# A change to a kernel

A Trainium2 kernel in Tile. Each change is traced through the code before it is run; then its result is given, and at the end why.

## The inputs

From the reference program:

~~~python
kernel_name = 'mk_flamingo_gated_d4_seqx_r8_aca9c9'
~~~

The reference program's inputs, by name, type and shape:

~~~text
x: float32 [16, 128, 128]
ctx_768: float32 [16, 77, 96]
g_xattn: float32 [4]
g_ffn: float32 [4]
L0_xattn_wq: float32 [128, 128]
L0_xattn_bq: float32 [128]
L0_xattn_wk: float32 [96, 128]
L0_xattn_bk: float32 [128]
L0_xattn_wv: float32 [96, 128]
L0_xattn_bv: float32 [128]
L0_xattn_wo: float32 [128, 128]
L0_xattn_bo: float32 [128]
L0_ffn_uzman_embeddings: float32 [8, 128]
L0_ffn_W1: float32 [8, 128, 512]
L0_ffn_b1: float32 [8, 512]
L0_ffn_W2: float32 [8, 512, 128]
L0_ffn_b2: float32 [8, 128]
L0_ffn_onbellek_durumu: float32 [8]
L1_xattn_Wq: float32 [128, 1024]
L1_xattn_Wk: float32 [96, 1024]
L1_xattn_Wv: float32 [96, 1024]
L1_xattn_Wo: float32 [1024, 128]
L1_xattn_bo: float32 [128]
L1_ffn_gate_w: float32 [128, 8]
L1_ffn_gate_b: float32 [8]
L1_ffn_expert_w: float32 [8, 128, 128]
L1_ffn_expert_b: float32 [8, 128]
L2_xattn_Wq: float32 [128, 128]
L2_xattn_bq: float32 [128]
L2_xattn_Wk: float32 [96, 128]
L2_xattn_bk: float32 [128]
L2_xattn_Wv: float32 [96, 128]
L2_xattn_bv: float32 [128]
L2_ffn_rms_w: float32 [128]
L2_ffn_gate_w: float32 [8, 128]
L2_ffn_W1: float32 [8, 128, 512]
L2_ffn_b1: float32 [8, 512]
L2_ffn_W2: float32 [8, 512, 128]
L2_ffn_b2: float32 [8, 128]
L3_xattn_Wq: float32 [128, 128]
L3_xattn_bq: float32 [128]
L3_xattn_Wk: float32 [96, 128]
L3_xattn_bk: float32 [128]
L3_xattn_Wv: float32 [96, 128]
L3_xattn_bv: float32 [128]
L3_xattn_Wo: float32 [128, 128]
L3_xattn_bo: float32 [128]
L3_ffn_W_fc: float32 [512, 128]
L3_ffn_ln_w: float32 [512]
L3_ffn_ln_b: float32 [512]
L3_ffn_W_proj: float32 [128, 512]
~~~

## The kernel

This version passes the check below. Parts that the changes do not touch are left out, as marked.

~~~python
from bisect import insort
from contextlib import ExitStack
import numpy as np
import concourse.bass as bass
import concourse.tile as tile
from concourse import mybir
from concourse._compat import with_exitstack
from concourse.ap import dram_disjoint_views
from concourse.masks import make_identity, make_upper_triangular
F32 = mybir.dt.float32
I32 = mybir.dt.int32
AF = mybir.ActivationFunctionType
# ... lines 13 to 15 left out
P = 128
B, S, D = 16, 128, 128
SK, DC = 77, 96
KP = 112
GB = 4
NG = B // GB
GT = GB * S
# ... lines 23 to 29 stand in the diff
TMAX = 2 * NT - 1
WX = 2 * HID + NC + D
LN_EPS = 1e-5
RMS_EPS = 1e-6
_WIDTHS = [
# ... lines 35 to 37 left out
    ("full", NT - 1), ("first", NE), ("later", NE), ("nth", TMAX),
# ... lines 39 to 44 left out
def _split(side):
    out, inside = [], None
    for w in side.replace("(", " ( ").replace(")", " ) ").split():
# ... lines 48 to 52 left out
        elif inside is not None:
            inside.append(w)
        else:
            out.append([w])
    return out
class Tile_:
    def __init__(self, tag, shape, dtype, name, nth):
        self.tag, self.shape, self.dtype, self.name, self.nth = tag, tuple(shape), dtype, name, nth
        self.free = int(np.prod(shape[1:]))
        self.users, self.seen, self.real, self.slot = [], [], None, None
class View:
    def __init__(self, base, calls, at, p0, fixed=None):
        self.base, self.calls, self.at, self.p0, self.fixed = base, calls, at, p0, fixed
    @property
    def shape(self):
        return self.at.shape
    def __getitem__(self, key):
        key = key if isinstance(key, tuple) else (key,)
# ... lines 71 to 77 stand in the diff
        for names, n in zip(left, self.at.shape):
            free = [a for a in names if a not in known]
            rest = n // int(np.prod([known[a] for a in names if a in known]))
            for a in free:
                known[a] = rest
        names = [a for g in left for a in g]
        at = self.at.reshape([known[a] for a in names])
        at = at.transpose([names.index(a) for g in right for a in g])
        at = at.reshape([int(np.prod([known[a] for a in g])) for g in right])
        fixed = self.region() if self.base.tag == "dram" else None
        return View(self.base, [*self.calls, ("turn", pattern, sizes)], at, self.p0, fixed)
    def to_broadcast(self, shape):
        return View(self.base, [*self.calls, ("wide", shape)], np.broadcast_to(self.at, shape), self.p0)
    def region(self):
        if self.fixed is not None:
            return self.fixed
        got = np.zeros(self.base.free, np.uint8)
        got[self.at[0].ravel()] = 1
        return self.p0, self.p0 + self.at.shape[0], int.from_bytes(np.packbits(got).tobytes(), "big")
    def made(self):
        v = self.base.real
        for c in self.calls:
            if c[0] == "get":
                v = v[c[1]]
            elif c[0] == "turn":
                v = v.rearrange(c[1], **c[2])
            else:
                v = v.to_broadcast(c[1])
        return v
def _real(v):
    return v.made() if isinstance(v, View) else v
# ... lines 109 to 111 left out
class Op:
    def __init__(self, n, engines, us, after, order, size):
        self.n, self.engines, self.us, self.after, self.order = n, engines, us, after, order
# ... lines 115 to 120 stand in the diff
        self.nth, self.work, self.full = 0, 0.0, True
    def run(self, t, us, dense):
        while us > 1e-9:
            k = int(t / self.LONG)
            while self.nth < k:
                share = self.work / self.LONG
                self.full = share >= (self.FEW if self.full else self.MANY)
                self.nth, self.work = self.nth + 1, 0.0
            speed = 1.0 if self.full else 0.5
            part = min(us, max((k + 1) * self.LONG - t, 1e-6) * speed)
            us -= part
            t += part / speed
            self.work += part / speed * dense
        return t
class Program:
# ... lines 136 to 141 stand in the diff
        for e in ("tensor", "vector", "scalar", "gpsimd", "sync"):
            setattr(self, e, _Engine(self, e))
        self.either = _Engine(self, "vector", "scalar")
        self.spare = _Engine(self, "vector", "gpsimd")
    def tile(self, shape, dtype, tag, name=None, real=None):
        nth = self.count.get(tag, 0)
        self.count[tag] = nth + 1
        self.slots.setdefault(tag, 2 if tag[:2] in ("g_", "r_") and tag[-1] == "8" else 1)
        t = Tile_(tag, shape, dtype, name, nth)
        t.real = real
# ... lines 152 to 158 stand in the diff
            op.engines = engines
        else:
            op = Op(len(self.ops), engines, us, landing, len(self.ops) + self.shift, size)
# ... lines 162 to 168 stand in the diff
                t = v.base
                p0, p1, mask = v.region()
                kept = []
                for other, q0, q1, m, w, g in t.seen:
                    hit = p0 < q1 and q0 < p1 and mask & m
                    if hit and (w or is_write) and other is not op and (g is None or g != group):
                        op.deps.add(other.n)
                    if not (is_write and group is None and p0 <= q0 and q1 <= p1 and m & ~mask == 0):
                        kept.append((other, q0, q1, m, w, g))
                kept.append((op, p0, p1, mask, is_write, group))
                t.seen = kept
                if t.real is None and t not in op.tiles:
                    op.tiles.append(t)
                    t.users.append(op)
        return op
    class _Joined:
        def __init__(self, prog, us):
            self.prog, self.us = prog, us
        def __enter__(self):
            p = self.prog
            op = Op(len(p.ops), None, [0.0], 0.0, len(p.ops) + p.shift, 0)
            p.ops.append(op)
            p.joined = op
        def __exit__(self, *_):
            if self.us is not None:
                self.prog.joined.us = [self.us]
                self.prog.joined.dense = min(1.0, self.prog.joined.streamed / self.us)
            self.prog.joined = None
    def together(self, us=None):
        return self._Joined(self, us)
    def forward(self, order, ahead, bias, busy):
        ops = self.ops
        weigh = dict.fromkeys(("tensor", "scalar", "gpsimd", "sync"), 0.0)
        weigh["vector"] = busy
# ... lines 203 to 209 stand in the diff
            op.left = len(op.deps)
            for t in op.tiles:
                if t.users[0] is op:
                    t.slot, t.left = None, len(t.users)
        for n in order:
            for t in ops[n].tiles:
                if t.slot is None:
                    t.slot, t.nth = -1, len(unplaced.setdefault(t.tag, []))
                    unplaced[t.tag].append(t.nth)
        ready = set()
        def get_ready(op):
            op.when = []
            for e in op.engines:
                ends = [
                    x.end + (self.LAG[x.engine] if x.engine != e or x.after else 0.0)
                    for x in (ops[d] for d in op.deps)
                ]
                op.when.append(max(ends, default=0.0))
# ... lines 228 to 231 left out
        def place(op, keep):
            at, got, mine = 0.0, [], {}
            for t in op.tiles:
# ... lines 235 to 239 left out
                if len(frees) - len(k) <= (self.reserve.get(t.tag, 1) if older and keep else 0):
                    return None
                when, i = frees[len(k)]
                k.append(t.nth)
                at = max(at, when)
                got.append((t, i))
            return at, got
        while len(out) < len(ops):
            best = None
            for keep in (True, False):
                for n in ready:
                    op = ops[n]
# ... lines 252 to 257 stand in the diff
                            t += self.LOAD
                        cost = us * weigh[e] + bias * (op.pos - oldest)
                        if best is not None and (t + cost if keep else op.pos) > best[0][0]:
                            continue
                        if got is None:
                            got = place(op, keep)
                        if got is None:
                            break
                        if op.pos > oldest + ahead and got[1] and keep:
                            if not any(x.left == 1 and x.slot >= 0 for x in op.tiles):
                                break
                        t = max(t, got[0])
                        key = (t + cost, op.pos) if keep else (op.pos, t)
                        if best is None or key < best[0]:
                            best = (key, op, e, t, got[1], us)
                if best is not None:
                    break
            if best is None:
                return None
            _, op, e, t, got, us = best
            op.engine, op.start = e, t
            op.end = clock.run(t, us, op.dense) if e == "tensor" else t + us
            free[e] = op.end
            if e in op.port:
# ... lines 282 to 287 stand in the diff
            for tl, i in got:
                tl.slot = i
                spaces[tl.tag].remove(next(x for x in spaces[tl.tag] if x[1] == i))
                unplaced[tl.tag].remove(tl.nth)
            ready.discard(op.n)
            out.append(op.n)
            for m in self.back[op.n]:
                ops[m].left -= 1
                if not ops[m].left:
                    get_ready(ops[m])
            for tl in op.tiles:
                tl.left -= 1
                if not tl.left:
                    when = max(u.end + self.LAG[u.engine] for u in tl.users)
                    insort(spaces[tl.tag], (when, tl.slot))
            while oldest < len(ops) and ops[order[oldest]].end is not None:
                oldest += 1
        return max(op.end for op in ops)
    def backward(self):
        ops = self.ops
        free = dict.fromkeys(("tensor", "vector", "scalar", "gpsimd", "sync"), 0.0)
        left = [len(b) for b in self.back]
# ... lines 310 to 312 left out
        for _ in ops:
            n = min(ready, key=lambda n: (max(when[n], free[ops[n].engine]), -ops[n].end, -n))
            op = ops[n]
            us = op.us[op.engines.index(op.engine)]
# ... lines 317 to 326 left out
        return sorted(range(len(ops)), key=lambda n: (-ends[n], n))
# ... lines 328 to 334 left out
        for _ in range(rounds):
# ... lines 336 to 344 left out
        for op, (op.start, op.end, op.engine) in zip(ops, times):
# ... lines 346 to 348 left out
        return sorted(ops, key=lambda op: (op.start, op.n))
    def emit(self, pools):
        order = self.arrange()
        with self.tc.manual_schedule():
            for op in order:
                for t in (t for t in op.tiles if t.real is None):
                    t.real = pools(t.tag).tile(
                        list(t.shape), t.dtype, tag=f"{t.tag}_{t.slot}", name=t.name
                    )
                engine = getattr(self.nc, op.engine)
# ... lines 359 to 361 left out
def n_of(v):
    return int(np.prod(v.shape[1:]))
class _Engine:
    def __init__(self, prog, *names):
        self.prog, self.names = prog, names
    def __getattr__(self, what):
        def recorded(*args, group=None, covers=None, **kw):
            every = [*args, *kw.values()]
            outs = [kw["out"]] if "out" in kw else [args[0]]
            if kw.get("accum_out") is not None:
                outs.append(kw["accum_out"])
            offsets = [v.ap for v in every if isinstance(v, Rows)]
            views = [v for v in every if isinstance(v, View)] + [v for v in offsets]
            writes = [v for v in outs if isinstance(v, View)]
            reads = [v for v in views if not any(v is w for w in writes)]
            def call(engine):
                f = what
                if f == "copy_any":
                    f = "copy" if engine is self.prog.nc.scalar else "tensor_copy"
                done = {
                    k: bass.IndirectOffsetOnAxis(ap=_real(v.ap), axis=0) if isinstance(v, Rows) else _real(v)
                    for k, v in kw.items()
                }
                getattr(engine, f)(*(_real(a) for a in args), **done)
            if covers is not None:
# ... lines 387 to 396 stand in the diff
                if e == "gpsimd" and "dma" not in what
                or e == "vector" and two and all(v.base.tag not in ("sc", "bank") for v in views)
# ... lines 399 to 405 stand in the diff
        if "dma" in what:
            src = kw.get("in_", args[1] if len(args) > 1 else None)
# ... lines 408 to 414 stand in the diff
            return 2 * max(0.112, 0.00084 * n_of(kw["rhs"])), 0.0, 0
        n = max([n_of(v) for v in (out, *args[1:]) if hasattr(v, "shape")])
        if engine == "gpsimd":
            if ALU.pow in args:
                return 0.8 + 0.06 * n, 0.0, 0
            return (0.12 + n / 1200 if what == "memset" else 0.25 + n / 620), 0.0, 0
        if engine == "scalar":
# ... lines 422 to 427 stand in the diff
    ctx: ExitStack, tc: tile.TileContext, x, ctxa, ctx4, cols, rows, b2s, emb, wqo0, wkv0, wx0,
    wq1, wk1, wv1, wo1, we1, wq2, wkv2, wx2, wqo3, wkv3, wf3, out,
):
    whole = ctx.enter_context(tc.tile_pool(name="whole", bufs=1))
    psum = ctx.enter_context(tc.tile_pool(name="psum", bufs=1, space=PSUM))
    slots = {
        "sc": 2, "bank": 4, "large": 11, "middle": 15, "kk": 6, "at": 4, "v3": 9, "mv": 3,
# ... lines 435 to 437 left out
    reserve = {"sc": 1, "bank": 2, "large": 4, "middle": 5, "v3": 3, "kk": 2, "at": 2}
    nc = Program(tc.nc, tc, slots, reserve)
    class Tiles:
        def tile(self, shape, dtype=F32, tag=None, name=None):
            return nc.tile(shape, dtype, tag, name)
    sb = Tiles()
    def sc_tile(name):
        return sb.tile([P, 2, 512], F32, tag="sc", name=name)
    def tp_tile(name):
        return sb.tile([P, 4, P], F32, tag="bank", name=name)
    def mm_tile(name):
        return sb.tile([P, 512], F32, tag="bank", name=name)
    def evac(o, i):
        nc.either.copy_any(o, i)
    def load(name, src, tag=None):
        t = sb.tile(list(src.shape), F32, tag=tag or name, name=name)
        nc.sync.dma_start(t, src)
        return t
# ... lines 456 to 459 left out
    ctx_sb = load("ctx_sb", ctxa)
# ... lines 461 to 465 left out
        at, w = COLS[name]
        return cs[:, at + i : at + (w if n is None else i + n)]
    ident_ = whole.tile([P, P], F32, tag="ident", name="ident")
    make_identity(tc.nc, ident_)
    ident = nc.tile([P, P], F32, "ident", "ident", real=ident_)
# ... lines 471 to 486 left out
    own = sb.tile([P, 3, 4, 8], F32, tag="own", name="own")
# ... lines 488 to 506 left out
    def normalised(o, i, mv, rstd, off, b):
        m, r, k = mv[:, b, 0:1], rstd[:, b : b + 1], off[:, b : b + 1]
        def call(engine):
# ... lines 510 to 516 left out
        us = [0.21 + n / 960, 0.27 + n / 1210]
# ... lines 518 to 521 left out
        xn = sb.tile([P, GB, D], F32, tag="middle", name=f"xn_{name}")
# ... lines 523 to 525 left out
    def transposed(xn, name, scale=None):
        tp = tp_tile(f"xnT_ps_{name}")
# ... lines 528 to 530 left out
        xnT = sb.tile([P, GT], F32, tag="middle", name=f"xnT_{name}")
# ... lines 532 to 537 left out
    def ctx_of(g, b=None, k=DC + 1):
        if b is None:
            return ctx_sb[:k, g * GK : (g + 1) * GK]
        return ctx_sb[:k, (g * GB + b) * SK : (g * GB + b + 1) * SK]
# ... lines 542 to 544 left out
        q = sb.tile([P, GT], F32, tag="middle", name=f"q_{name}")
# ... lines 546 to 554 left out
        v = sb.tile([SK, GB * heads, dh + 1], F32, tag="middle", name=f"v_{name}")
# ... lines 556 to 558 left out
    def probabilities(scores, n, scale, name):
        shape = list(scores.shape)
        mx = sb.tile([P, 8], F32, tag="mx", name=f"mx_{name}")[:, :n]
        at = sb.tile([P, 8, SK], F32, tag="at", name=f"at_{name}")[:, :n, :]
# ... lines 563 to 567 left out
        else:
            wide = mx_v[:, :, None].to_broadcast(shape)
        nc.vector.tensor_reduce(mx_v, scores, AX.X, ALU.max)
        nc.vector.tensor_tensor(at_v, scores, wide, ALU.subtract)
        nc.scalar.activation(at, at, AF.Exp, scale=scale)
        return at
    def keys_first(at, slots, name):
        tp = tp_tile(f"aT_ps_{name}")
        with nc.together():
            for i, s in enumerate(slots):
                nc.tensor.transpose(tp[:SK, i, :], at[:, s, :], ident)
        aT = sb.tile([SK, 4, P], F32, tag="middle", name=f"aT_{name}")
        evac(aT, tp[:SK])
        return aT
    def add_row(g, row):
        wide = bos[:, None, row * D : (row + 1) * D].to_broadcast([P, GB, D])
        nc.gpsimd.tensor_tensor(xs[g], xs[g], wide, ALU.add)
    def add_to(xv, y, t):
        nc.vector.scalar_tensor_tensor(xv, y, t, xv, ALU.mult, ALU.add)
    def narrow_values(g, wv, n):
# ... lines 588 to 607 stand in the diff
    def narrow_heads(layer, wqo, wkv, bq, row, t, groups):
        for g in groups:
            n = f"a{layer}_{g}"
            mm = mm_tile(f"k_ps_{n}")
            nc.tensor.matmul(mm[:, :GK], lhsT=wkv[: DC + 1, :D], rhs=ctx_of(g), start=True, stop=True)
            kr = sb.tile([P, GB, SK], F32, tag="middle", name=f"kr_{n}")
            evac(kr, mm[:, :GK].rearrange("p (b j) -> p b j", b=GB))
            kk = sb.tile([P, GB, 4, SK], F32, tag="kk", name=f"kk_{n}")
            shape = [P, GB, 4, SK]
            nc.gpsimd.tensor_tensor(
                kk,
                kr[:, :, None, :].to_broadcast(shape),
                col("hmask")[:, None, :, None].to_broadcast(shape),
                ALU.mult,
            )
            vbs = narrow_values(g, wkv[: DC + 1, D : 2 * D], n)
# ... lines 624 to 626 left out
            oT = sb.tile([P, GB, S], F32, tag="middle", name=f"oT_{n}")
            for b in range(GB):
                scs = [sc_tile(f"sc_{n}_{b}_{hf}") for hf in range(2)]
                for hf in range(2):
                    with nc.together(0.72):
                        for i in range(2):
                            r = 32 * (2 * hf + i)
                            nc.tensor.matmul(
                                scs[hf][:, i, :PK],
                                lhsT=q[r : r + 32, b * S : (b + 1) * S],
# ... lines 637 to 639 left out
                            )
                ats, chunks = [], []
                for hf in range(2):
# ... lines 643 to 672 stand in the diff
                                    lhsT=w[: a.shape[0]], rhs=a, start=(c == 0), stop=(c == 2),
                                )
                rs = sb.tile([P, S], F32, tag="rs", name=f"rs_{n}_{b}")
                nc.vector.reciprocal(rs, av[:, P : 2 * P])
                nc.vector.tensor_tensor(oT[:, b, :], av[:, :P], rs, ALU.mult)
            y = mm_tile(f"y_{n}")
            with nc.together():
                for b in range(GB):
                    nc.tensor.matmul(
                        y[:, b * D : (b + 1) * D], lhsT=oT[:, b, :], rhs=wqo[:, D : 2 * D],
# ... lines 683 to 695 stand in the diff
                    for par in range(2):
# ... lines 697 to 710 stand in the diff
            for i in range(4):
                kk = sb.tile([P, GB, 4, SK], F32, tag="kk", name=f"kk_{n}_{i}")
                for j in range(2):
                    sc = sc_tile(f"k_ps_{n}_{i}_{j}")
                    for k in range(2):
                        h = 4 * i + 2 * j + k
                        nc.tensor.matmul(
                            sc[:, k, :GK], lhsT=heads1_sb[:, h * P : (h + 1) * P],
                            rhs=ctx_of(g, k=DC), start=True, stop=True,
                        )
                    evac(
                        kk[:, :, 2 * j : 2 * j + 2, :].rearrange("p b h j -> p h b j"),
                        sc[:, :, :GK].rearrange("p h (b j) -> p h b j", b=GB),
                    )
                kks.append(kk)
# ... lines 726 to 740 stand in the diff
                    with nc.together():
                        for i in range(2):
                            nc.tensor.matmul(
                                sc[:, i, : 4 * SK], lhsT=xnT[:, b * S : (b + 1) * S],
                                rhs=kks[2 * hf + i][:, b].rearrange("p h j -> p (h j)"),
                                start=True, stop=True,
                            )
                    scores = sc[:, :, : 4 * SK].rearrange("p a (h j) -> p a h j", h=4)
                    at = probabilities(scores, 8, 64.0**-0.5, m)
                    rs = sb.tile([P, 8], F32, tag="rs1", name=f"rs_{m}")
                    nc.vector.tensor_reduce(rs, at, AX.X, ALU.add)
                    nc.vector.reciprocal(rs, rs)
# ... lines 753 to 778 stand in the diff
        for g in groups:
            n = f"a2_{g}"
            mm = mm_tile(f"k_ps_{n}")
            nc.tensor.matmul(mm[:, :GK], lhsT=wkv[: DC + 1, :D], rhs=ctx_of(g), start=True, stop=True)
            kk = sb.tile([P, GK], F32, tag="kk", name=f"kk_{n}")
            evac(kk, mm[:, :GK])
            v = v_proj(g, wkv[:, D : 2 * D], 1, n)
            xnT = transposed(layernorm(g, n), n)
            q = q_proj(xnT, wq, bq, n)
            sc = sc_tile(f"sc_{n}")[:, 0, :GK].rearrange("p (b j) -> p b j", b=GB)
            for b in range(GB):
                nc.tensor.matmul(
                    sc[:, b, :], lhsT=q[:, b * S : (b + 1) * S], rhs=kk[:, b * SK : (b + 1) * SK],
                    start=True, stop=True,
                )
            at = probabilities(sc, GB, 1.0, n)
            aT = keys_first(at, range(GB), n)
# ... lines 796 to 812 left out
        def make(self, shape, tag, name=""):
# ... lines 814 to 849 left out
    def route0(R, d, t):
# ... lines 851 to 857 left out
        sc = R.small("g_sc")
# ... lines 859 to 931 left out
    def add_expert_biases(g, w, b2, n):
        tp = tp_tile(f"wT_ps_{n}")
# ... lines 934 to 945 left out
        shape = [(NE + TMAX) * P, D]
        return nc.tile(shape, F32, "dram", name, real=tc.dram_tile(shape, F32, name=name))
# ... lines 948 to 978 left out
    def send(d, t):
# ... lines 980 to 985 left out
        at = mm_tile(f"place_ps_{n}")[:, : (NT + 1) * NE].rearrange("p (i e) -> p i e", e=NE)
# ... lines 987 to 1009 left out
        base = R.make([P, NE], "r_base")
# ... lines 1011 to 1018 left out
        nc.vector.tensor_tensor(row, row, col("first")[:, None, :].to_broadcast(R.e3), ALU.add)
        nc.vector.tensor_tensor(row, row, sel, ALU.mult)
        d.idx = sb.tile([P, 2, NT], I32, tag=f"r_idx{d.hf}", name=f"idx_{n}")
        last = R.per_token("r_last")
# ... lines 1023 to 1051 left out
        else:
            part = R.small("r_part")
# ... lines 1054 to 1058 left out
    def sorted_experts(ds, wx, act):
        layer = ds[0].layer
        scale = col("rms_w") if layer == 2 else None
        first = [[(d, e) for e in range(NE)] for d in ds]
        later = [[(d, NE + j) for j in range(d.more)] for d in ds]
        runs = [later[0][:NE], later[0][NE:], first[0], first[1], later[1][:NE], later[1][NE:]]
# ... lines 1065 to 1067 left out
        for i, (d, j) in enumerate(tiles_):
            if j < NE and d is ds[1]:
                of_tile.append(of_tile[i - NE])
            else:
                of_tile.append(len(order))
                order.append((d, j))
        columns = {}
        def load_columns(k):
            d, j = order[k]
            wt = sb.tile([P, WX], F32, tag="large", name=f"wx_{layer}_{k}")
            if j < NE:
                nc.sync.dma_start(wt, wx[j])
            else:
                at = d.owner[0:1, j - NE : j - NE + 1]
# ... lines 1082 to 1088 stand in the diff
            d, j = runs[c][0]
            k = len(runs[c])
            t = sb.tile([P, NE, D], F32, tag="large", name=f"rows_{layer}_{c}")
            nc.sync.dma_start(
                t[:, :k, :], d.rows[j * P : (j + k) * P].rearrange("(k p) d -> p k d", p=P)
            )
            rows_in.append(t)
            rows_T.append(sb.tile([P, NE, P], F32, tag="large", name=f"rowsT_{layer}_{c}"))
        quads = [(c, k) for c, r in enumerate(runs) for k in range(0, len(r), GB)]
        where = [
            (q, c, u) for q, (c, k) in enumerate(quads) for u in range(k, min(k + GB, len(runs[c])))
        ]
        def turn_rows(q):
# ... lines 1102 to 1105 left out
            tp = tp_tile(f"rT_ps_{layer}_{q}")
# ... lines 1107 to 1114 left out
        for i, (d, j) in enumerate(tiles_):
# ... lines 1116 to 1120 left out
            wt = columns[of_tile[i]]
            sc = mm_tile(f"h_ps_{layer}_{i}")
            h = sb.tile([P, HID], F32, tag="middle", name=f"h_{layer}_{i}")
# ... lines 1124 to 1157 left out
    def linear_experts(g, xnT, w, n):
        we = we1_sb.rearrange("p e f -> p (e f)")
        for i in range(GB):
            sc = sc_tile(f"y_{n}_{i}")
# ... lines 1162 to 1166 left out
            part = sb.tile([P, 4, D], F32, tag="middle", name=f"part_{n}_{i}")
# ... lines 1168 to 1175 left out
    def ternary():
# ... lines 1177 to 1190 left out
        for i in range(2):
            wv = wf3_sb[:, i * HID : (i + 1) * HID]
            neg = sb.tile([P, 2, GT], F32, tag="large", name=f"t_neg_{i}")[:, 0, :]
# ... lines 1194 to 1197 left out
    def ternary_ffn(g, t):
# ... lines 1199 to 1201 left out
        for i in range(2):
            sc = sc_tile(f"h_ps_{n}_{i}")
# ... lines 1204 to 1209 left out
            h = sb.tile([P, 2, HID], F32, tag="large", name=f"h_{n}_{i}")
# ... lines 1211 to 1214 left out
        for b in range(GB):
            h = hs[b]
            normalised(h, h, *stats, b)
            tp = tp_tile(f"hT_ps_{n}_{b}")
# ... lines 1219 to 1221 left out
            hT = sb.tile([P, NC, S], F32, tag="middle", name=f"hT_{n}_{b}")
# ... lines 1223 to 1242 left out
    def load_router():
# ... lines 1244 to 1257 left out
        nc.tensor.transpose(rp[:, NE : 2 * NE], emb_u, ident[:NE, :NE])
# ... lines 1259 to 1262 left out
    def room(tag):
        return psum if tag in ("sc", "bank") else whole
    zero = sb.tile([P, D], F32, tag="junk", name="zero")
    nc.gpsimd.memset(zero, 0.0)
    for t in sorted_x:
        k = t.shape[0] // P
        nc.gpsimd.dma_start(
            t.rearrange("(k p) d -> p k d", p=P), zero[:, None, :].to_broadcast([P, k, D])
        )
    a0 = (0, wqo0_sb, wkv0_sb, col("bq0"), 0, gate(0))
    narrow_heads(*a0, [0])
    route = load_router()
    b2_sb = load("b2_sb", b2s)
# ... lines 1276 to 1282 stand in the diff
        settle(d, 0)
        settle(d, 1)
        send(d, t)
    narrow_heads(*a0, [1])
# ... lines 1287 to 1298 stand in the diff
        w = route1(Route(n, GB), [xnT], gate(5))
        add_expert_biases(g, w, b2_sb, n)
        linear_experts(g, xnT, w, n)
    for g in range(NG):
        wide_heads(gate(1), [g])
        linear_ffn(g)
        one_head(wq2_sb, wkv2_sb, col("bq2"), gate(2), [g])
        if g % 2:
# ... lines 1307 to 1313 stand in the diff
        narrow_heads(3, wqo3_sb, wkv3_sb, col("bq3"), 2, gate(3), [g])
        ternary_ffn(g, gate(7))
    nc.emit(room)
def _wide(v):
    return np.broadcast_to(v[None, :], (P, v.shape[0]))
def _experts(w1, b1, w2, b2):
    w2 = w2.reshape(NE, NC, P, D).transpose(0, 2, 1, 3).reshape(NE, P, HID)
    b1 = b1.reshape(NE, NC, P).transpose(0, 2, 1)
    return np.concatenate([w1, w2, b1, np.broadcast_to(b2[:, None, :], (NE, P, D))], axis=2)
def _arrays(i):
    def under(w, b):
        return np.concatenate([w, b[None, :]], axis=0)
    def padded(a):
        return np.concatenate([a, np.zeros((KP - DC - 1, a.shape[1]), np.float32)], axis=0)
    def kv(p, k="Wk", v="Wv"):
        return padded(
            np.concatenate([under(i[p + k], i[p + "bk"]), under(i[p + v], i[p + "bv"])], axis=1)
        )
# ... lines 1332 to 1338 stand in the diff
        "bq0": i["L0_xattn_bq"][:, None],
        "bq2": i["L2_xattn_bq"][:, None],
        "bq3": i["L3_xattn_bq"][:, None],
        "rms_w": i["L2_ffn_rms_w"][:, None],
        "ln_w": i["L3_ffn_ln_w"].reshape(NC, P).T,
        "ln_b": i["L3_ffn_ln_b"].reshape(NC, P).T,
        "gate1": i["L1_ffn_gate_w"],
        "gate2": i["L2_ffn_gate_w"].T,
        "gate1_b": _wide(i["L1_ffn_gate_b"]),
        "cache": _wide(i["L0_ffn_onbellek_durumu"]),
        "hmask": heads.astype(np.float32),
        "tri": _wide(tri.astype(np.float32).reshape(-1)),
        "full": _wide(np.arange(1, NT, dtype=np.float32) * P),
        "first": _wide(np.arange(NE, dtype=np.float32) * P),
        "later": _wide((NE - 1 - np.arange(NE, dtype=np.float32)) * P),
        "nth": _wide(np.arange(TMAX, dtype=np.float32)),
        "pmask": (pair // SK == np.arange(4)).astype(np.float32).reshape(P, 12),
    }
    ctxT = i["ctx_768"].reshape(B * SK, DC).T
    ctxa = np.concatenate([ctxT, np.ones((1, B * SK), np.float32)], axis=0)
    ctx4 = np.broadcast_to(ctxa.reshape(DC + 1, B, 1, SK), (DC + 1, B, 4, SK)).reshape(DC + 1, -1)
# ... lines 1360 to 1366 stand in the diff
        "emb": i["L0_ffn_uzman_embeddings"],
        "wqo0": np.concatenate([i["L0_xattn_wq"], i["L0_xattn_wo"]], axis=1),
        "wkv0": kv("L0_xattn_", "wk", "wv"),
# ... lines 1370 to 1376 stand in the diff
        "wkv2": kv("L2_xattn_"),
        "wx2": _experts(*(i[f"L2_ffn_{k}"] for k in ("W1", "b1", "W2", "b2"))),
        "wqo3": np.concatenate([i["L3_xattn_Wq"], i["L3_xattn_Wo"]], axis=1),
        "wkv3": kv("L3_xattn_"),
        "wf3": np.concatenate(
            [
                i["L3_ffn_W_fc"].T,
                i["L3_ffn_W_proj"].T.reshape(NC, P, D).transpose(1, 0, 2).reshape(P, NC * D),
            ],
            axis=1,
        ),
    }
def kernel(**inputs):
# ... lines 1390 to 1392 left out
    arrays, args = {}, []
    for name, a in _arrays({k: np.asarray(v) for k, v in inputs.items()}).items():
# ... lines 1395 to 1403 left out
~~~

## The check

Each version is built for the chip and then run in the instruction-level simulator with its race detector on. The run must end, and the outputs must be finite and agree with the reference within bounds. A version can fail by a data race, a semaphore race, a deadlock, NaN or inf, wrong values, a read of memory that it has not written, or a refusal by the build. The simulator fills memory that was never written with NaN and refuses most reads of bytes that still belong to an earlier tile. Tile gives a tile its slot at its first write; tiles of one tag take their slots in the order in which the code first writes them, while other ready work may be reordered; a deadlock over slots is found when the kernel is built. The race detector takes semaphore waits and drains, with what follows from them, as order. Queue order serves between TensorE's matmuls and transposes, except in the row-tile case below; on another engine it does not order a compute instruction's write after an earlier compute instruction's read, whatever the distance. It also counts as data races, when nothing orders them, two engines on one PSUM bank and 32-partition quadrant, reads included; two matmuls from different row tiles of one tiling mode into one bank and quadrant; and two Pool instructions in which different Q7 cores both read or both write the same 16 partitions, the cores being counted from each operand's start partition. A wait on an engine's compute instruction covers its earlier compute instructions. Most reads of SBUF or PSUM bytes last written under another tensor's name are refused, padding included.

## Change 1, to the kernel above

~~~diff
--- before.py
+++ after.py
@@ -23,7 +23,7 @@
 GK = GB * SK
 NH = 16
 PK = 4 * SK
-CHUNKS = ((0, P), (P, P), (2 * P, PK - 2 * P))
+CH = 103
 NE, HID = 8, 512
 NC = HID // P
 NT = 2 * GB
@@ -71,7 +71,7 @@
         p0 = self.p0
         if isinstance(key[0], slice):
             p0 += key[0].indices(self.at.shape[0])[0]
-        return View(self.base, [*self.calls, ("get", key)], self.at[key], p0)
+        return View(self.base, [*self.calls, ("get", key)], self.at[key], p0, self.fixed)
     def rearrange(self, pattern, **sizes):
         left, right = (_split(s) for s in pattern.split("->"))
         known = dict(sizes)
@@ -115,6 +115,7 @@
         self.size, self.calls, self.deps, self.tiles = size, [], set(), []
         self.start = self.end = self.engine = None
         self.dense, self.streamed, self.port, self.table = 1.0, 0.0, (), None
+        self.mode, self.first_mode = None, None
 class _Clock:
     LONG, FEW, MANY = 3.413, 0.40, 0.78
     def __init__(self):
@@ -136,6 +137,7 @@
     LAG = {"tensor": 0.25, "vector": 0.08, "scalar": 0.08, "gpsimd": 0.1, "sync": 0.1}
     RATE = 290e3
     LOAD = 1.28
+    TURN = 0.092
     def __init__(self, nc, tc, slots, reserve):
         self.nc, self.tc, self.slots, self.reserve = nc, tc, slots, reserve
         self.ops, self.count, self.joined, self.shift = [], {}, None, 0
@@ -152,7 +154,7 @@
         at = np.broadcast_to(np.arange(t.free).reshape(1, *shape[1:]), shape)
         return View(t, [], at, 0)
     def record(self, engines, call, reads, writes, us, landing=0.0, group=None, size=0, streamed=0.0,
-               port=(), table=None):
+               port=(), table=None, mode=None):
         if self.joined is not None:
             op = self.joined
             op.us = us if op.engines is None else [a + b for a, b in zip(op.us, us)]
@@ -162,7 +164,9 @@
             self.ops.append(op)
         op.calls.append(call)
         op.streamed += streamed
-        op.port, op.table = port, table
+        op.port, op.table, op.mode = port, table, mode
+        if op.first_mode is None:
+            op.first_mode = mode
         op.dense = min(1.0, op.streamed / max(op.us[0], 1e-3))
         for views, is_write in ((reads, False), (writes, True)):
             for v in views:
@@ -203,7 +207,7 @@
         free = dict.fromkeys(("tensor", "vector", "scalar", "gpsimd", "sync"), 0.0)
         spaces = {tag: [(0.0, i) for i in range(n)] for tag, n in self.slots.items()}
         unplaced, out, wire, oldest = {}, [], 0.0, 0
-        clock, port, table = _Clock(), 0.0, 0
+        clock, port, table, mode = _Clock(), 0.0, 0, None
         for k, n in enumerate(order):
             op = ops[n]
             op.pos, op.end = k, None
@@ -252,6 +256,8 @@
                     got = None
                     for e, when, us in zip(op.engines, op.when, op.us):
                         t = max(free[e], when)
+                        if e == "tensor" and op.first_mode != mode:
+                            t = max(t, free[e] + self.TURN)
                         if e in op.port:
                             t = max(t, port)
                         if op.table not in (None, table):
@@ -282,6 +288,8 @@
                 port = op.end
             if op.table is not None:
                 table = op.table
+            if e == "tensor":
+                mode = op.mode
             if op.after:
                 wire = max(wire, op.end) + op.size / self.RATE
                 op.end = wire + op.after
@@ -387,10 +395,12 @@
                 writes.append(covers)
             costs = [self.cost(e, what, args, kw, outs[0]) for e in self.names]
             us = [c[0] for c in costs]
-            streamed = 0.0
+            streamed, mode = 0.0, None
             if self.names[0] == "tensor":
                 moved, passes = (args[2], 1) if what == "transpose" else (kw["rhs"], 2)
                 streamed = passes * n_of(moved) / 1200 * moved.shape[0] / 128
+                fixed = args[1] if what == "transpose" else kw["lhsT"]
+                mode = tuple(n if n <= 64 else P for n in (fixed.shape[0], n_of(fixed)))
             two = what[:6] in ("tensor", "scalar") and what not in ("tensor_reduce",)
             port = tuple(
                 e for e in self.names
@@ -399,7 +409,7 @@
             )
             table = TABLES.get(args[2]) if what == "activation" else None
             return self.prog.record(
-                self.names, call, reads, writes, us, costs[0][1], group, costs[0][2], streamed, port, table
+                self.names, call, reads, writes, us, costs[0][1], group, costs[0][2], streamed, port, table, mode
             )
         return recorded
     def cost(self, engine, what, args, kw, out):
@@ -408,7 +418,7 @@
             size = 4 * min(int(np.prod(v.shape)) for v in (out, src))
             if what == "indirect_dma_start":
                 return 1.27, 2.6, 65536
-            return (1.0 if engine == "gpsimd" else 0.08), 1.9, size
+            return (1.0 if engine == "gpsimd" else 0.08), 1.9 + min(1.4, size / 4e5), size
         if engine == "tensor":
             if what == "transpose":
                 return 0.109, 0.0, 0
@@ -422,6 +432,8 @@
             extra = 0.1 if isinstance(kw.get("bias"), View) else 0.0
             extra += 0.2 if kw.get("accum_out") is not None else 0.0
             return 0.17 + n / 1210 + extra, 0.0, 0
+        if what == "reciprocal":
+            return 0.13 + n / 155, 0.0, 0
         return 0.17 + n / 960 + (0.05 if what == "scalar_tensor_tensor" else 0.0), 0.0, 0
 @with_exitstack
 def tile_gated_blocks(
@@ -588,20 +600,20 @@
         got = []
         for b in range(GB):
             at = (g * GB + b) * PK
-            cx = sb.tile([KP, 3 * P], F32, tag="v3", name=f"cx_{n}_{b}")
-            nc.sync.dma_start(cx, ctx4[:, at : at + 3 * P])
+            cx = sb.tile([KP, 3 * CH], F32, tag="v3", name=f"cx_{n}_{b}")
+            nc.sync.dma_start(cx, ctx4[:, at : at + 3 * CH])
             vp = mm_tile(f"v_ps_{n}_{b}")[:, : 3 * D]
             with nc.together():
                 for c in range(3):
                     nc.tensor.matmul(
-                        vp[:, c * D : (c + 1) * D],
-                        lhsT=cx[: DC + 1, c * P : (c + 1) * P], rhs=wv,
+                        vp[:CH, c * D : (c + 1) * D],
+                        lhsT=cx[: DC + 1, c * CH : (c + 1) * CH], rhs=wv,
                         start=True, stop=True,
                     )
-            vr = sb.tile([P, 3, 4, 32], F32, tag="v3", name=f"vr_{n}_{b}")
-            evac(vr, vp.rearrange("p (c k d) -> p c k d", c=3, k=4))
-            vb = sb.tile([P, 3, 4, 32], F32, tag="v3", name=f"vb_{n}_{b}")
-            mask = own.rearrange("p c h d -> p c (h d)")[:, :, None, :].to_broadcast([P, 3, 4, 32])
+            vr = sb.tile([CH, 3, 4, 32], F32, tag="v3", name=f"vr_{n}_{b}")
+            evac(vr, vp[:CH].rearrange("p (c k d) -> p c k d", c=3, k=4))
+            vb = sb.tile([CH, 3, 4, 32], F32, tag="v3", name=f"vb_{n}_{b}")
+            mask = own[:CH].rearrange("p c h d -> p c (h d)")[:, :, None, :].to_broadcast([CH, 3, 4, 32])
             nc.gpsimd.tensor_tensor(vb, vr, mask, ALU.mult)
             got.append(vb)
         return got
@@ -643,30 +655,23 @@
                     scores = scs[hf][:, :, :PK].rearrange("p a (h j) -> p a h j", h=4)
                     at = probabilities(scores, 8, 8.0**-0.5, f"{n}_{b}_{hf}")
                     ats.append(at.rearrange("p r j -> p (r j)"))
-                for hf in range(2):
-                    tp = tp_tile(f"aT_ps_{n}_{b}_{hf}")
+                for c in range(3):
+                    m = min(CH, PK - c * CH)
+                    tp = tp_tile(f"aT_ps_{n}_{b}_{c}")
                     with nc.together():
-                        for i in range(4):
-                            at = PK * (i // 2) + P * (i % 2)
-                            nc.tensor.transpose(tp[:, i, :], ats[hf][:, at : at + P], ident)
-                    aT = sb.tile([P, 4, P], F32, tag="middle", name=f"aT_{n}_{b}_{hf}")
-                    evac(aT, tp)
-                    chunks += [[aT[:, 0, :], aT[:, 1, :]], [aT[:, 2, :], aT[:, 3, :]]]
-                last = CHUNKS[2][1]
-                tp = tp_tile(f"aTr_ps_{n}_{b}")
-                with nc.together():
-                    for k in range(4):
-                        at = PK * (k % 2) + 2 * P
-                        nc.tensor.transpose(tp[:last, k, :], ats[k // 2][:, at : at + last], ident)
-                aT = sb.tile([last, 4, P], F32, tag="middle", name=f"aTr_{n}_{b}")
-                evac(aT, tp[:last])
+                        for k in range(4):
+                            at = PK * (k % 2) + c * CH
+                            nc.tensor.transpose(tp[:m, k, :], ats[k // 2][:, at : at + m], ident)
+                    aT = sb.tile([m, 4, P], F32, tag="middle", name=f"aT_{n}_{b}_{c}")
+                    evac(aT, tp[:m])
+                    chunks.append(aT)
                 av = mm_tile(f"av_{n}_{b}")
                 ones_of = own.rearrange("p c h d -> p c (h d)")
-                with nc.together(1.4):
+                with nc.together(1.6):
                     for sums in range(2):
                         for c in range(3):
                             for k in range(4):
-                                a = (chunks[k] + [aT[:, k, :]])[c]
+                                a = chunks[c][:, k, :]
                                 w = ones_of[:, c, :] if sums else vbs[b][:, c, k, :]
                                 nc.tensor.matmul(
                                     av[32 * k : 32 * k + 32, sums * P : (sums + 1) * P],
@@ -683,13 +688,14 @@
                         start=True, stop=True,
                     )
             add_to(xs[g].rearrange("p b d -> p (b d)"), y, t)
-    def wide_weights():
-        wq = sb.tile([P, 8 * P], F32, tag="large", name="wq_1")
-        nc.sync.dma_start(wq, wq1)
-        wk = sb.tile([P, 8 * DC], F32, tag="large", name="wk_1")
-        nc.sync.dma_start(wk, wk1)
+    def fused(name, tag, left, right):
+        lt = sb.tile([P, 8 * DC], F32, tag="large", name=f"{name}_l")
+        nc.sync.dma_start(lt, left)
+        rt = sb.tile([P, 8 * P], F32, tag="large", name=f"{name}_r")
+        nc.sync.dma_start(rt.rearrange("p (c d) -> p c d", d=P), right)
+        got = sb.tile([DC, NH * P], F32, tag=tag, name=name)
         for i in range(2):
-            sc = sc_tile(f"wqk_ps_{i}")
+            sc = sc_tile(f"{name}_ps_{i}")
             for c in range(4):
                 at = 4 * i + c
                 with nc.together(0.3):
@@ -697,14 +703,40 @@
                         rows = slice(64 * par, 64 * par + 64)
                         nc.tensor.matmul(
                             sc[:DC, par, c * P : (c + 1) * P],
-                            lhsT=wk[rows, at * DC : (at + 1) * DC],
-                            rhs=wq[rows, at * P : (at + 1) * P], start=True, stop=True,
+                            lhsT=lt[rows, at * DC : (at + 1) * DC],
+                            rhs=rt[rows, at * P : (at + 1) * P], start=True, stop=True,
                         )
-            half_of = heads1_sb[:, 8 * i * P : 8 * (i + 1) * P]
-            half_of = half_of.rearrange("p (c k d) -> p c k d", k=2, d=P)
+            part = got[:, 8 * i * P : 8 * (i + 1) * P]
+            part = part.rearrange("p (c k d) -> p c k d", k=2, d=P)
             for par in range(2):
-                evac(half_of[:, :, par, :], sc[:DC, par].rearrange("p (c d) -> p c d", d=P))
+                evac(part[:, :, par, :], sc[:DC, par].rearrange("p (c d) -> p c d", d=P))
+        return got
+    shape_u = [2 * B, 8 * SK, D]
+    all_u = nc.tile(shape_u, F32, "dram", "all_u", real=tc.dram_tile(shape_u, F32, name="all_u"))
+    def half_of(b, i):
+        return all_u[2 * b + i : 2 * b + i + 1]
+    def send_values(wvo, c):
+        first, n = c * P, min(P, B * SK - c * P)
+        for i in range(2):
+            sc = sc_tile(f"u_ps_{c}_{i}")
+            for j in range(2):
+                nc.tensor.matmul(
+                    sc[:n, j, :], lhsT=ctx_sb[:DC, first : first + n],
+                    rhs=wvo[:, (2 * i + j) * 512 : (2 * i + j + 1) * 512], start=True, stop=True,
+                )
+            u = sb.tile([P, 8, D], F32, tag="large", name=f"u_{c}_{i}")
+            evac(u[:n], sc[:n].rearrange("p a (h d) -> p (a h) d", d=D))
+            at = first
+            while at < first + n:
+                b, k = divmod(at, SK)
+                m = min(SK - k, first + n - at)
+                nc.sync.dma_start(
+                    half_of(b, i).rearrange("o (h k) d -> (o k) h d", h=8)[k : k + m],
+                    u[at - first : at - first + m],
+                )
+                at += m
     def wide_heads(t, groups):
+        rest = 8 * SK - 4 * P
         for g in groups:
             n = f"a1_{g}"
             kks = []
@@ -726,15 +758,16 @@
             xnT = transposed(layernorm(g, n), n)
             add_row(g, 1)
             for b in range(GB):
-                v = sb.tile([SK, NH, 64], F32, tag="large", name=f"v_{n}_{b}")
-                sc = sc_tile(f"v_ps_{n}_{b}")
-                for j in range(2):
-                    nc.tensor.matmul(
-                        sc[:SK, j, :], lhsT=ctx_of(g, b, DC), rhs=wv1_sb[:, j * 512 : (j + 1) * 512],
-                        start=True, stop=True,
+                us, ats = [], []
+                for hf in range(2):
+                    m = f"{n}_{b}_{hf}"
+                    u = sb.tile([P, 5, D], F32, tag="large", name=f"u_{m}")
+                    rows = half_of(g * GB + b, hf).rearrange("o r d -> (o r) d")
+                    nc.sync.dma_start(
+                        u[:, :4, :], rows[: 4 * P].rearrange("(c p) d -> p c d", p=P)
                     )
-                evac(v, sc[:SK].rearrange("p a (h d) -> p (a h) d", d=64))
-                oTs = []
+                    nc.sync.dma_start(u[:rest, 4, :], rows[4 * P :])
+                    us.append(u)
                 for hf in range(2):
                     m = f"{n}_{b}_{hf}"
                     sc = sc_tile(f"sc_{m}")
@@ -753,26 +786,28 @@
                     nc.gpsimd.tensor_tensor(
                         at, at, rs[:, :, None].to_broadcast([P, 8, SK]), ALU.mult
                     )
-                    tp = tp_tile(f"oT_ps_{m}")
-                    for i in range(2):
-                        aT = keys_first(at, range(4 * i, 4 * i + 4), f"{m}_{i}")
-                        with nc.together(0.55):
-                            for j in range(4):
-                                par = j % 2
-                                nc.tensor.matmul(
-                                    tp[64 * par : 64 * par + 64, 2 * i + j // 2, :],
-                                    lhsT=v[:, 8 * hf + 4 * i + j, :], rhs=aT[:, j, :],
-                                    start=True, stop=True,
-                                )
-                    oT = sb.tile([P, 4, S], F32, tag="middle", name=f"oT_{m}")
-                    evac(oT, tp)
-                    oTs.append(oT)
+                    ats.append(at.rearrange("p r j -> p (r j)"))
+                pieces = []
+                for hf in range(2):
+                    tp = tp_tile(f"aT_ps_{n}_{b}_{hf}")
+                    with nc.together():
+                        for c in range(4):
+                            nc.tensor.transpose(tp[:, c, :], ats[hf][:, c * P : (c + 1) * P], ident)
+                    aT = sb.tile([P, 4, P], F32, tag="middle", name=f"aT_{n}_{b}_{hf}")
+                    evac(aT, tp)
+                    pieces += [(aT[:, c, :], us[hf][:, c, :]) for c in range(4)]
+                tp = tp_tile(f"aTr_ps_{n}_{b}")
+                with nc.together():
+                    for hf in range(2):
+                        nc.tensor.transpose(tp[:rest, hf, :], ats[hf][:, 4 * P :], ident)
+                aT = sb.tile([P, 2, P], F32, tag="middle", name=f"aTr_{n}_{b}")
+                evac(aT[:rest], tp[:rest, :2, :])
+                pieces += [(aT[:rest, hf, :], us[hf][:rest, 4, :]) for hf in range(2)]
                 y = mm_tile(f"y_{n}_{b}")[:, :D]
                 with nc.together():
-                    for c in range(8):
+                    for c, (a, u) in enumerate(pieces):
                         nc.tensor.matmul(
-                            y, lhsT=oTs[c // 4][:, c % 4, :], rhs=wo1_sb[:, c, :],
-                            start=(c == 0), stop=(c == 7),
+                            y, lhsT=a, rhs=u, start=(c == 0), stop=(c == len(pieces) - 1)
                         )
                 add_to(xs[g][:, b, :], y, t)
     def one_head(wq, wkv, bq, t, groups):
@@ -1082,7 +1117,7 @@
                 def call(engine):
                     e = engine.value_load(at.made(), min_val=0, max_val=NE - 1)
                     engine.dma_start(wt.made(), wx[bass.ds(e, 1)].rearrange("o p f -> (o p) f"))
-                nc.record(("sync",), call, [at], [wt], [0.3], 2.1, None, 4 * P * WX)
+                nc.record(("sync",), call, [at], [wt], [0.3], 3.4, None, 4 * P * WX)
             columns[k] = wt
         rows_in, rows_T = [], []
         def load_rows(c):
@@ -1276,7 +1311,6 @@
     we1_sb = load("we1_sb", we1.rearrange("e d f -> d e f"))
     wq2_sb = load("wq2_sb", wq2)
     wkv2_sb = load("wkv2_sb", wkv2)
-    wv1_sb = load("wv1_sb", wv1)
     f0 = [Dispatch(0, i, 2) for i in range(2)]
     f2 = [Dispatch(2, i, 1) for i in range(2)]
     def route_half(d, t):
@@ -1287,12 +1321,11 @@
     route_half(f0[0], gate(4))
     narrow_heads(*a0, [2, 3])
     route_half(f0[1], gate(4))
+    heads1_sb = fused("heads1_sb", "heads1", wk1, wq1.rearrange("p (c d) -> p c d", d=P))
+    heads2_sb = fused("heads2_sb", "heads2", wv1, wo1.rearrange("(c p) d -> p c d", p=P))
+    for c in range(-(-B * SK // P)):
+        send_values(heads2_sb, c)
     sorted_experts(f0, wx0, AF.Gelu)
-    wide_w = sb.tile([P, NH * P + 8 * D], F32, tag="wide_w", name="wide_w")
-    heads1_sb = wide_w[:DC, : NH * P]
-    wo1_sb = wide_w[:, NH * P : NH * P + 8 * D].rearrange("p (c d) -> p c d", d=D)
-    nc.sync.dma_start(wo1_sb, wo1.rearrange("(c p) d -> p c d", p=P))
-    wide_weights()
     def linear_ffn(g):
         n = f"f1_{g}"
         xnT = transposed(layernorm(g, n), n)
@@ -1307,7 +1340,7 @@
             route_half(f2[g // 2], gate(6))
     wqo3_sb = load("wqo3_sb", wqo3, tag="wqo0_sb")
     wkv3_sb = load("wkv3_sb", wkv3, tag="wkv0_sb")
-    wf3_sb = load("wf3_sb", wf3, tag="wv1_sb")
+    wf3_sb = load("wf3_sb", wf3, tag="heads2")
     ternary()
     sorted_experts(f2, wx2, AF.Silu)
     for g in range(NG):
@@ -1332,7 +1365,7 @@
     def by_head(w):
         return w.T.reshape(NH // 2, P, w.shape[0]).transpose(1, 0, 2).reshape(P, -1)
     heads = (np.arange(P)[:, None] % 32) // 8 == np.arange(4)[None, :]
-    pair = np.arange(3 * P).reshape(3, P).T[:, :, None]
+    pair = np.arange(P)[:, None, None] + CH * np.arange(3)[None, :, None]
     tri = np.arange(NE)[None, :] < np.arange(NE)[:, None]
     parts = {
         "g": np.concatenate([_wide(i["g_xattn"]), _wide(i["g_ffn"])], axis=1),
@@ -1360,7 +1393,7 @@
     return {
         "x": i["x"],
         "ctxa": padded(ctxa),
-        "ctx4": padded(np.concatenate([ctx4, ctx4[:, : 3 * P - PK]], axis=1)),
+        "ctx4": padded(np.concatenate([ctx4, ctx4[:, : 3 * CH - PK]], axis=1)),
         "cols": np.concatenate([parts[n] for n, _ in _WIDTHS], axis=1),
         "rows": _wide(np.concatenate([i["L0_xattn_bo"], i["L1_xattn_bo"], i["L3_xattn_bo"]])),
         "b2s": i["L1_ffn_expert_b"],
@@ -1370,7 +1403,7 @@
         "wx0": _experts(*(i[f"L0_ffn_{k}"] for k in ("W1", "b1", "W2", "b2"))),
         "wq1": by_head(i["L1_xattn_Wq"]),
         "wk1": by_head(i["L1_xattn_Wk"]),
-        "wv1": i["L1_xattn_Wv"],
+        "wv1": by_head(i["L1_xattn_Wv"]),
         "wo1": i["L1_xattn_Wo"],
         "we1": i["L1_ffn_expert_w"],
         "wq2": i["L2_xattn_Wq"],
~~~

### Trace

1. Hunks in order.
- `CH = 103` replaces `CHUNKS`; 3·103 = 309, PK = 308.
- `View.__getitem__` now passes `self.fixed` on, which changes DRAM regions in the planner.
- `mode`, `TURN` and cost edits change only the plan: the order, the engine of `either` and `normalised` ops, and the slots.
- `narrow_values`: `cx` is [112, 309]; `vp`, `vr`, `vb`, `own` are cut to 103 partitions.
- `narrow_heads`: three "bank" tiles and three "middle" `aT` tiles of 103, 103, 102 rows.
- `fused` replaces `wide_weights`: "large" `lt`, `rt`, "sc" tiles, new tags "heads1", "heads2".
- New DRAM tile `all_u` [32, 616, 128], with `half_of` and `send_values`.
- `wide_heads` loads `u` [128, 5, 128] from `all_u` and runs ten accumulating matmuls into `y`.
- `wv1_sb` and `wide_w` go; `wf3_sb` takes tag "heads2".
- Host: `pair`, the `ctx4` padding, `wv1` by head.

2. Narrow chunks. Is every pair covered once, and is the mask aligned? The transposes read `at = PK*(k%2) + c*CH` with width m. For k odd the starts are 308, 411, 514, and the last ends at 514+102 = 616 = 8·77, in bounds. `pair = p + 103c` matches row p of chunk c. Pair 308 (c=2, p=102) gives 308//77 = 4, so its mask is zero, and `lhsT=w[: a.shape[0]]` drops that row. The last `cx` load (batch 15) reads 4620..4929. `ctx4` has 4928 columns plus `3*CH - PK` = 1, an exact fit. `vp[:CH]` is written and `vp[:CH]` is read. `evac(aT, tp[:m])` reads only transposed rows. The lines filling `own` from "pmask" are left out; the mask keeps its shape (P, 12).

3. `av` accumulation. The first matmul per quadrant k and per `sums` has `start=(c == 0)`. The sums=1 start clears the bits of a group already complete. Contraction rows 103/103/102 start at partition 0, so all use row tile 0, where the old last chunk of 52 rows used a smaller size. Groups in different quadrants of one bank are independent by the Trainium skill, "PSUM — Partial Sum Buffer".

4. `fused` for heads2. `by_head(Wv)` takes Wv [96, 1024], transposes it to [1024, 96] and gives [128, 8·96] = `8*DC`. Rows 64·par.. of chunk `at` are head 2·at+par. `wo1.rearrange("(c p) d -> p c d")` gives the same head on the same rows. The product is [96, 128] = Wv_h·Wo_h. Do the two row tiles (partitions 0 and 64) share a bank? They write `sc[:DC, par, ...]`, and each `par` is 512 fp32 = one bank, so they are apart. `part[:, :, par, :]` places head 8i+2c+par at column 128h. `got` is fully written over i, par.

5. `send_values`. B·SK = 1232 = 9·128 + 80, so c runs 0..9. The rhs columns (2i+j)·512 hold heads 8i+4j..+3, so `u[:, a*4+h]` is head 8i+slot and `i` equals the `hf` of the scores (`kks[2*hf+i]` holds heads 4·(2hf+i)..). The copies run as follows.
- c=0: (b0, k0, m77), then (b1, k0, m51).
- c=1, first=128: (b1, k51, m26), (b2, k0, m77), (b3, k0, m25).
- c=9, first=1152: (b14, k74, m3), (b15, k0, m77), ending at 1232.

Row h·77+k of a half receives key k of head h, which is the `(r j)` order of `at`. All 616 rows of all 32 halves get written. Each destination element is named once, with 512-byte runs. The removed `v` also used `ctx_of(g, b, DC)` without the bias row, so the arithmetic is the same product regrouped in fp32.

6. Regions on `all_u`. Does the planner order loads after stores? `half_of` slices partition 2b+i with `fixed=None`. The rearrange then sets `fixed = self.region()` to (2b+i, 2b+i+1, all ones), and the changed `__getitem__` keeps it through `[k : k + m]`, `rows[: 4*P]` and the second rearrange. Batch 1 has two stores to one region. The second depends on the first and evicts it from `seen`; the load depends on the second, so the chain holds. Emission sorts by `(op.start, op.n)`, and a dependent starts after its producer's end. Tile then sees stores before loads on a `tc.dram_tile` and generates the waits.

7. Does propagating `fixed` change other DRAM views? For `sorted_x`, `t.rearrange(...)` and `d.rows[...].rearrange(...)` end on the rearrange, so they are unchanged. For SBUF tiles `fixed` is None after a rearrange. Further DRAM uses in lines 948 to 1058 and 1124 to 1157 are left out; propagation can only give the pre-rearrange region, a superset.

8. `wide_heads`. rest = 616 − 512 = 104. `u[:, :4]` and `u[:104, 4]` are loaded, and the pieces read exactly `us[hf][:, c]` and `us[hf][:rest, 4]`. The transposes of `ats[hf][:, 512:]` write `tp[:104, hf]`; the evac reads `tp[:rest, :2]` into `aT[:rest]`, which is all that is read. The matmul has lhsT [K, 128 tokens] and rhs [K, 128], K = 128 or 104, from partition 0, with one `start` on c=0. Output `y` is [tokens, D], as `add_to` needs. `at` is normalised before the transposes.

9. Slots. The joined `y` op holds three "middle" tiles of 15, two "large" of 11 and one "bank". The "at" tag holds 2 of 4. The narrow `av` op holds three "middle" tiles, as before. "heads1" and "heads2" get one slot by `setdefault`. `wf3_sb` follows the last `send_values` read of `heads2_sb`; `place` hands out the slot only after release. Nothing in `fused` or `send_values` waits on a later op, so no cycle shows. `heads1_sb` is a local of the enclosing function assigned before `wide_heads` runs.

10. SBUF per partition. Removed: "wide_w" at 3072·4 = 12288 B, and tag "wv1_sb" at max(4096, `wf3`). `wf3` is `W_fc.T` plus NC·D = 512 columns; `wf3_sb[:, i*HID:(i+1)*HID]` for i<2 indicates 1024 columns, 4096 B. Added: two tags of 2048·4 = 8192 B. The net change is 16384 − 16384 = 0. "large" stays sized by WX = 1156·4 = 4624 B; the new tiles are 3072, 4096 and 2560 B. "v3" keeps 1536 B through `vr`.

11. Operands. The GpSimd `tensor_tensor(vb, vr, mask)` runs on SBUF only, with 103 partitions, every operand from partition 0, so cores and partitions agree with neighbouring Pool work. The stores read `u` from partitions such as 77 or 26, with the partition in dim 0, as the Trainium skill, "DMA: Bandwidth & Descriptors", requires. Evacs start at partition 0. The `rt` load has a 3D destination with partitions first.

12. Weighing. Indices, masks, head order, accumulation flags and space all agree, and no certain fault appears. The riskiest new access is the load `rows[: 4 * P]` from `all_u` after the split stores; it is closed by `self.fixed` being passed in `__getitem__`, which keeps the stores ahead in emission. What remains is the new schedule interacting with left-out lines. The forecast is a pass.

Verdict before the run: it passes the check (chance of passing: 80 in 100).

### Result

The version passed the check.

## Why change 1 passed

A near version produced NaN or inf:

~~~text
NonfiniteError: all_u_73 has 65536 nan elements, 100%
~~~

From that version to this one:

~~~diff
--- before.py
+++ after.py
@@ -72,5 +72,5 @@
         if isinstance(key[0], slice):
             p0 += key[0].indices(self.at.shape[0])[0]
-        return View(self.base, [*self.calls, ("get", key)], self.at[key], p0)
+        return View(self.base, [*self.calls, ("get", key)], self.at[key], p0, self.fixed)
     def rearrange(self, pattern, **sizes):
         left, right = (_split(s) for s in pattern.split("->"))
@@ -707,11 +707,13 @@
                             rhs=rt[rows, at * P : (at + 1) * P], start=True, stop=True,
                         )
-            half_of = got[:, 8 * i * P : 8 * (i + 1) * P]
-            half_of = half_of.rearrange("p (c k d) -> p c k d", k=2, d=P)
+            part = got[:, 8 * i * P : 8 * (i + 1) * P]
+            part = part.rearrange("p (c k d) -> p c k d", k=2, d=P)
             for par in range(2):
-                evac(half_of[:, :, par, :], sc[:DC, par].rearrange("p (c d) -> p c d", d=P))
+                evac(part[:, :, par, :], sc[:DC, par].rearrange("p (c d) -> p c d", d=P))
         return got
-    shape_u = [B, NH, SK, D]
+    shape_u = [2 * B, 8 * SK, D]
     all_u = nc.tile(shape_u, F32, "dram", "all_u", real=tc.dram_tile(shape_u, F32, name="all_u"))
+    def half_of(b, i):
+        return all_u[2 * b + i : 2 * b + i + 1]
     def send_values(wvo, c):
         first, n = c * P, min(P, B * SK - c * P)
@@ -730,5 +732,5 @@
                 m = min(SK - k, first + n - at)
                 nc.sync.dma_start(
-                    all_u[b, 8 * i : 8 * i + 8, k : k + m, :].rearrange("h k d -> k h d"),
+                    half_of(b, i).rearrange("o (h k) d -> (o k) h d", h=8)[k : k + m],
                     u[at - first : at - first + m],
                 )
@@ -757,14 +759,13 @@
             add_row(g, 1)
             for b in range(GB):
-                rows = all_u[g * GB + b].rearrange("h k d -> (h k) d")
                 us, ats = [], []
                 for hf in range(2):
                     m = f"{n}_{b}_{hf}"
                     u = sb.tile([P, 5, D], F32, tag="large", name=f"u_{m}")
-                    at = hf * 8 * SK
+                    rows = half_of(g * GB + b, hf).rearrange("o r d -> (o r) d")
                     nc.sync.dma_start(
-                        u[:, :4, :], rows[at : at + 4 * P].rearrange("(c p) d -> p c d", p=P)
+                        u[:, :4, :], rows[: 4 * P].rearrange("(c p) d -> p c d", p=P)
                     )
-                    nc.sync.dma_start(u[:rest, 4, :], rows[at + 4 * P : at + 8 * SK])
+                    nc.sync.dma_start(u[:rest, 4, :], rows[4 * P :])
                     us.append(u)
                 for hf in range(2):
~~~

The weak place is the order of the `wide_heads` loads from `all_u` after the `send_values` stores. The deciding rule comes from the code: `record` adds a dependency only where `p0 < q1 and q0 < p1 and mask & m`, and `emit` follows the planned order. A load without that edge can be emitted first, and Tile then sees a read ahead of the writes.

In the near version the integer index `all_u[b, ...]` left `p0` at 0, so every store covered the range 0 to 8. The loads sliced after `rearrange`, which dropped `fixed`. For hf=1, `rows[at : at + 4 * P]` began at 8·77 = 616 and met no store. Its size, 512·128 = 65536, matches "65536 nan elements, 100%". The hf=0 load of the same size met the stores with k = 0 of head 0, so it could not be wholly unwritten; the failing read is an hf=1 load. The tail loads (104·128 = 13312 elements, from 512 or 1128) were unordered too.

In the passing version `half_of` slices `all_u[2 * b + i : 2 * b + i + 1]`, `rearrange` fixes that whole half as the region, and `__getitem__` passes `self.fixed` on. Stores and loads of one half therefore always hit. Both the slice and the propagation are needed. The NaN is the simulator's fill; neither version was run on a chip.

The trace in hindsight. One claim is false as a general statement: step 7 calls the pre-rearrange region "a superset". `region()` looks only at `self.at[0]`, so after an integer index such as the near version's `all_u[g * GB + b]` it gives range 0 to 16 with the mask of head 0 alone, which does not contain the hf=1 rows. Step 6 decided it: it followed the region (2b+i, 2b+i+1, all ones) from `half_of` through `rearrange` and `__getitem__`, and chained the split stores to the load. Step 12 credited `self.fixed` alone; the slice in `half_of` is equally needed. Step 2 rested on left-out lines for `own`, step 7 for the other DRAM views, and step 10 inferred the width of `wf3`. The pass settles these and the new schedule for this simulator run only.

To carry over. When a kernel plans its own emission order from `region()` and a change adds a DRAM staging tensor, compute the region of each store and each load by hand through every index, slice and `rearrange`, and confirm that they overlap for every half and tail piece.
